# A change to a kernel

A Trainium2 kernel in raw Bass. Each change is traced through the code before it is run; then its result is given, and at the end why.

## The inputs

From the reference program:

~~~python
kernel_name = 'mk_early_fusion_embed_d1_tok_img1024_r4_9fd216'
~~~

The reference program's inputs, by name, type and shape:

~~~text
x: float32 [2, 1, 1024, 256]
x_txt: int32 [2, 32]
L0_tok_W1: float32 [256, 128]
L0_tok_b1: float32 [128]
L0_tok_W2: float32 [128, 1]
L0_tok_b2: float32 [1]
L0_txt_w: float32 [8000, 256]
L0_attn_Wq: float32 [256, 256]
L0_attn_bq: float32 [256]
L0_attn_Wk: float32 [256, 256]
L0_attn_bk: float32 [256]
L0_attn_Wv: float32 [256, 256]
L0_attn_bv: float32 [256]
L0_attn_Wo: float32 [256, 256]
L0_attn_bo: float32 [256]
L0_attn_orf: float32 [64, 16]
L0_ffn_U1: float32 [256, 64]
L0_ffn_V1: float32 [64, 1024]
L0_ffn_b1: float32 [1024]
L0_ffn_U2: float32 [1024, 64]
L0_ffn_V2: float32 [64, 256]
L0_ffn_b2: float32 [256]
~~~

## The kernel

This version passes the check below. Parts that the changes do not touch are left out, as marked.

~~~python
from contextlib import ExitStack
import concourse.bass as bass
from concourse import mybir
ALU = mybir.AluOpType
ACT = mybir.ActivationFunctionType
AX = mybir.AxisListType
F32 = mybir.dt.float32
F32R = mybir.dt.float32r
I32 = mybir.dt.int32
U32 = mybir.dt.uint32
P = 128
CHUNKS = 3
TILES = 3
BLK = 32
KERNEL_EPS = 1e-6
NORM_EPS = 1e-5
TOK_COLS = [("ident", 128), ("W1", 256), ("b1", 1), ("W2", 1), ("b2", 1)]
RAW_COLS = [("WkT", 512), ("WqT", 512), ("orf", 512), ("norm_block", 512), ("V1", 1024)]
ROW_COLS = [("WvT", 512), ("bv", 256), ("bo", 256), ("bk", 2), ("bq", 2)]
REST_COLS = [("norm_cols", 32), ("head_mask", 128), ("WoT", 512), ("U1", 256), ("U2", 512), ("V2", 256), ("b1f", 8), ("b2f", 256)]
def width(columns):
    return sum(n for _, n in columns)
def build(nc, x, ids_in_dram, emb, tok_w, raw_w, row_w, rest_w, out):
    B, _, X, D = x.shape
    TXT = ids_in_dram.shape[0]
    VOCAB = emb.shape[0]
    L = X + TXT
    N = L // CHUNKS
    ROWS = [P, P, N - 2 * P]
    TXT0 = ROWS[2] - TXT
    G = CHUNKS * TILES
    NC = B * CHUNKS
    KD = D // P
    DK, M = 16, 64
    HPH = P // DK
    PAIRS = D // DK // 2
    PPH = PAIRS // KD
    RANK, FF = 64, 1024
    FT = FF // P
    FORDER = [f // 2 + FT // 2 * (f % 2) for f in range(FT)]
    RING = 3
    NB = KD * N // BLK
    assert KD * P == D and 2 * M == P and PPH * 2 * DK == P and N <= 512 and 2 * RANK == P and N % BLK == 0
    ctx = ExitStack()
    with ctx:
        def sb(name, shape, dt=F32):
            return ctx.enter_context(nc.sbuf_tensor(name, shape, dt))
        def sem(name):
            return ctx.enter_context(nc.semaphore(name))
# ... lines 50 to 53 left out
        flat = work[:].rearrange("p c a n -> p (c a n)")
        def part(tile, columns, name):
            at = 0
            for n, wide in columns:
                if n == name:
                    return tile[:, at:at + wide]
                at += wide
        def halves(ap, k=KD):
            return ap.rearrange("p (k n) -> p k n", k=k)
        idn = part(tokw, TOK_COLS, "ident")
# ... lines 64 to 66 left out
        bvr, bor, bkc, bqc = (part(roww, ROW_COLS, n) for n in ("bv", "bo", "bk", "bq"))
        wo = halves(part(restw, REST_COLS, "WoT"))
        u1 = halves(part(restw, REST_COLS, "U1"))
        u2 = halves(part(restw, REST_COLS, "U2"), FT)
        v2, b1f, b2r, ncol, mask = (part(restw, REST_COLS, n) for n in ("V2", "b1f", "b2f", "norm_cols", "head_mask"))
        raw = flat[:, 0:width(RAW_COLS)]
        at = width(RAW_COLS)
        xh = flat[:, at:at + G * D].rearrange("p (g d) -> p g d", d=D)
        at += G * D
        xT = flat[:, at:at + 2 * KD * N].rearrange("p (s k n) -> p s k n", s=2, k=KD)
        at += 2 * KD * N
        hT = flat[:, at:at + 2 * TILES * P].rearrange("p (s n) -> p s n", s=2)
        at += 2 * TILES * P
        txt = flat[0:TXT, at:at + B * D].rearrange("p (b d) -> p b d", b=B)
        assert at + B * D <= CHUNKS * PAIRS * N
        wk = sb("wk", [P, 2, KD, D], F32R)
        wq = sb("wq", [P, 2, KD, D], F32R)
        orf = sb("orf", [P, 2, HPH * M], F32R)
        nblk = sb("nblk", [P, HPH * M], F32R)
        v1 = sb("v1", [P, 2, FF], F32R)
        ones = sb("ones", [P, 2 * DK])
# ... lines 88 to 90 left out
        ids = sb("ids", [TXT, B], I32)
        idf = sb("idf", [TXT, 4, B])
        idu = sb("idu", [TXT, B], U32)
        lg = sb("lg", [P, 6, G])
        hb = sb("hb", [P, B * G, D])
# ... lines 96 to 106 left out
        qs = sb("qs", [P, 2, KD, N], F32R)
        sq = sb("sq", [P, KD, N])
        qsq = sb("qsq", [P, 2, KD, N], F32R)
        knT = sb("knT", [P, N])
        kn = sb("kn", [P, TILES, KD, HPH])
        kphi = sb("kphi", [P, RING, KD, HPH * M])
        ksum = sb("ksum", [P, KD * HPH * M])
        kvm = sb("kvm", [P, 2 * KD, P])
        kvr = sb("kvr", [P, 2, 2 * KD])
        kvs = sb("kvs", [P, 2 * KD, P])
        rden = sb("rden", [P, KD, N])
        rec = sb("rec", [P, NB, 2])
        att = sb("att", [P, CHUNKS, KD, N])
        h2 = sb("h2", [P, G, D])
        den = [kphi[:, c].rearrange("p k m -> p (k m)")[:, 0:KD * N] for c in range(CHUNKS)]
        xln2T = sb("xln2T", [P, KD, N])
        pS = sb("pS", [P, 2, N], F32R)
        uT = sb("uT", [P, N])
        ps = ctx.enter_context(nc.psum_tensor("ps", [P, 8, 512], F32))
        ids_loaded, tok_in, raw_in, row_in, rest_in = (sem(n) for n in ("ids_loaded", "tok_in", "raw_in", "row_in", "rest_in"))
        x_in = [sem(f"x_in{c}") for c in range(CHUNKS)]
        txt_in, consts_set, pads_set = sem("txt_in"), sem("consts_set"), sem("pads_set")
        ids_safe, txt_gathered, txt_masked = sem("ids_safe"), sem("txt_gathered"), sem("txt_masked")
        hi_split, lo_split = sem("hi_split"), sem("lo_split")
        xT_turned, xT_ready = sem("xT_turned"), sem("xT_ready")
        tok_done, tanh_done, energy_done = sem("tok_done"), sem("tanh_done"), sem("energy_done")
        logit_ready, expw_done, h_ready = sem("logit_ready"), sem("expw_done"), sem("h_ready")
        var_ready, rstd_ready, xln_ready = sem("var_ready"), sem("rstd_ready"), sem("xln_ready")
        xlnT_turned, xlnT_ready = sem("xlnT_turned"), sem("xlnT_ready")
        v_done, v_ready, vsum_ready, hb_ready = sem("v_done"), sem("v_ready"), sem("vsum_ready"), sem("hb_ready")
# ... lines 137 to 140 left out
        kproj_done, karg_ready, kphi_ready = sem("kproj_done"), sem("karg_ready"), sem("kphi_ready")
# ... lines 142 to 152 left out
        ND_BANKS = [(2, 4), (6, 2), (4, 6)]
        KN_BANKS = [0, 4]
        WO_BANKS = [0, 4, 0]
        def tile_cols(t):
            return slice(t * P, t * P + ROWS[t])
        block = ctx.enter_context(nc.Block())
        @block.sync
        def _(sp):
            def load_x(c):
                b, cc = divmod(c, CHUNKS)
                t0 = cc * N
                sp.dma_start(xh[:, cc * TILES:cc * TILES + 2, :],
                             x[b, 0, t0:t0 + 2 * P, :].rearrange("(t p) d -> p t d", p=P)).then_inc(x_in[cc], 16)
                rows = ROWS[2] if cc < CHUNKS - 1 else TXT0
                sp.dma_start(xh[0:rows, cc * TILES + 2, :],
                             x[b, 0, t0 + 2 * P:t0 + 2 * P + rows, :]).then_inc(x_in[cc], 16)
            sp.dma_start(ids[:], ids_in_dram).then_inc(ids_loaded, 16)
            load_x(0)
            load_x(1)
            load_x(2)
            sp.dma_start(raw, raw_w).then_inc(raw_in, 16)
            def load_txt(b):
                sp.dma_start(xh[TXT0:TXT0 + TXT, G - 1, :], txt[:, b, :]).then_inc(txt_in, 16)
            sp.wait_ge(txt_masked, B)
            load_txt(0)
            for c in range(CHUNKS, NC):
                sp.wait_ge(xln_ready, c - CHUNKS + 1)
                sp.wait_ge(hb_ready, (c - CHUNKS + 1) * TILES)
                load_x(c)
            load_txt(1)
            with sp.Fori(0, B) as b:
                sp.wait_ge(kvall_done, b + 1)
                sp.dma_start(vs[0][:], vs[1][:]).then_inc(v_moved, 16)
                for c in range(CHUNKS):
                    t0 = c * N
                    sp.wait_ge(fin_ready, b * G + (c + 1) * TILES + 1)
                    sp.dma_start(out[b, t0:t0 + 2 * P, :].rearrange("(t p) d -> p t d", p=P),
                                 h2[:, c * TILES:c * TILES + 2, :]).then_inc(out_stored, 16)
                    sp.dma_start(out[b, t0 + 2 * P:t0 + N, :], h2[0:ROWS[2], c * TILES + 2, :]).then_inc(out_stored, 16)
            sp.wait_ge(out_stored, B * 16 * 2 * CHUNKS + 1)
            sp.wait_ge(v_moved, B * 16)
        @block.gpsimd
        def _(pool):
# ... lines 196 to 214 left out
            def sum_v(c):
                b, cc = divmod(c, CHUNKS)
                for t in range(TILES):
                    g = cc * TILES + t
                    pool.wait_ge(v_ready, c * TILES + t + 1)
                    if g >= 1:
                        r = ROWS[t]
                        a = vs[b][0:r, 0, :] if g == 1 else vs[b][0:r, G, :]
                        if g >= 2:
                            pool.wait_ge(vsum_ready, b * (G - 1) + g - 1)
                        nc.gpsimd.tensor_tensor(vs[b][0:r, G, :], a, vs[b][0:r, g, :], ALU.add).then_inc(vsum_ready, 1)
            def split_lo(dst, src, hi, n):
                pool.wait_ge(hi_split, n)
                nc.gpsimd.tensor_tensor(dst, src, hi.bitcast(F32), ALU.subtract).then_inc(lo_split, 1)
            for c in range(NC):
                cols = slice(c % CHUNKS * TILES, (c % CHUNKS + 1) * TILES)
                pool.wait_ge(var_ready, c + 1)
                nc.gpsimd.tensor_tensor(ve[:, cols], mv[:, cols, 1], neps[:], ALU.add).then_inc(pool_step, 1)
                steps[0] += 1
                pool.wait_ge(pool_step, steps[0])
                nc.gpsimd.tensor_tensor(rs[:, cols], ve[:, cols], mhalf[:], ALU.pow).then_inc(rstd_ready, 1)
                if c == 0:
                    pool.wait_ge(row_in, 16)
                for t in range(TILES):
                    g, r = c % CHUNKS * TILES + t, ROWS[t]
                    nc.gpsimd.tensor_tensor(hb[0:r, c * TILES + t, :], xh[0:r, g, :], bor[0:r, :], ALU.add).then_inc(hb_ready, 1)
                if c == 0:
                    split_lo(wk[:, 1], halves(part(raw, RAW_COLS, "WkT")), wk[:, 0], 1)
                if c == 1:
                    split_lo(wq[:, 1], halves(part(raw, RAW_COLS, "WqT")), wq[:, 0], 2)
                if c == 2:
                    split_lo(v1[:, 1], part(raw, RAW_COLS, "V1"), v1[:, 0], 5)
                if c >= 2:
                    sum_v(c - 2)
            sum_v(NC - 2)
            sum_v(NC - 1)
            pool.wait_ge(vsum_ready, B * (G - 1))
            FIRST = steps[0]
            with pool.Fori(0, B) as b:
                for g in range(1, G):
                    r = ROWS[g % TILES]
                    pool.wait_ge(kphi_ready, b * KD * G + KD * (g + 1))
                    if g == 1:
                        nc.gpsimd.tensor_tensor(ksum[:], kphi[:, 0].rearrange("p k m -> p (k m)"),
                                                kphi[:, 1].rearrange("p k m -> p (k m)"), ALU.add).then_inc(ksum_ready, 2)
                    else:
                        pool.wait_ge(ksum_ready, b * G + g)
                        nc.gpsimd.tensor_tensor(ksum[0:r, :], ksum[0:r, :], kphi[0:r, g % RING].rearrange("p k m -> p (k m)"),
                                                ALU.add).then_inc(ksum_ready, 1)
                steps[0] = 0
                def rstd2(c):
# ... lines 266 to 274 left out
                    power.then_inc(pool_step, 1)
                    nc.gpsimd.tensor_tensor(nm[:], zero[:], mv[:, cols, 0], ALU.subtract).then_inc(pool_step, 1)
                    steps[0] += 2
                    pool.wait_ge(pool_step, FIRST + b * (CHUNKS + 2) + steps[0])
                    nc.gpsimd.tensor_tensor(nmr[:], nm[:], rs[:, cols], ALU.mult).then_inc(rstd2_ready, 1)
                def add_b2(c):
                    pool.wait_ge(xln2_ready, b * CHUNKS + c + 1)
                    for t in range(TILES):
                        g, r = c * TILES + t, ROWS[t]
                        nc.gpsimd.tensor_tensor(h2[0:r, g, :], h2[0:r, g, :], b2r[0:r, :], ALU.add).then_inc(h2b_ready, 1)
                for c in range(CHUNKS):
                    rstd2(c)
                for c in range(CHUNKS):
                    add_b2(c)
        @block.scalar
        def _(act):
            act.dma_start(tokw[:], tok_w).then_inc(tok_in, 16)
            act.wait_ge(consts_set, 1)
            nc.scalar.activation(lg[:, 3, :], neps[:, 0:1].to_broadcast([P, G]), ACT.Exp)
            act.wait_ge(tok_in, 16)
            def split_hi(c):
                if c == 0:
                    act.wait_ge(raw_in, 16)
                    nc.scalar.activation(wk[:, 0], halves(part(raw, RAW_COLS, "WkT")), ACT.Copy).then_inc(hi_split, 1)
                if c == 1:
                    nc.scalar.activation(wq[:, 0], halves(part(raw, RAW_COLS, "WqT")), ACT.Copy).then_inc(hi_split, 1)
                if c == 2:
                    nc.scalar.activation(orf[:, 0], part(raw, RAW_COLS, "orf"), ACT.Copy, scale=float(DK) ** -0.25).then_inc(hi_split, 1)
                    nc.scalar.activation(nblk[:], part(raw, RAW_COLS, "norm_block"), ACT.Copy).then_inc(hi_split, 1)
                    nc.scalar.activation(v1[:, 0], part(raw, RAW_COLS, "V1"), ACT.Copy).then_inc(hi_split, 1)
            def turn_x(c):
                act.wait_ge(xT_turned, c + 1)
                if c >= 2:
                    act.wait_ge(tok_done, c - 1)
                nc.scalar.activation(xT[:, c % 2], ps[:, 0:KD, 0:N], ACT.Copy).then_inc(xT_ready, 1)
            def turn_xln(c):
                act.wait_ge(xlnT_turned, c + 1)
                nc.scalar.activation(xlnT[:, c], ps[:, 6:8, 0:N], ACT.Copy).then_inc(xlnT_ready, 1)
            turn_x(0)
            for c in range(NC):
# ... lines 315 to 318 left out
                if c == 0:
                    act.dma_start(roww[:], row_w).then_inc(row_in, 16)
                if c == 2:
                    act.dma_start(restw[:], rest_w).then_inc(rest_in, 16)
                if c + 1 < NC:
                    turn_x(c + 1)
                act.wait_ge(logit_ready, c + 1)
                cols = slice(c % CHUNKS * TILES, (c % CHUNKS + 1) * TILES)
                nc.scalar.activation(lg[:, 3, cols], lg[:, 2, cols], ACT.Exp).then_inc(expw_done, 1)
                split_hi(c)
                if c >= 1:
                    turn_xln(c - 1)
            def keys(b, c, hh):
                act.wait_ge(k_done, (b * CHUNKS + c) * KD + hh + 1)
                if c >= 1:
                    act.wait_ge(kproj_done, (b * CHUNKS + c) * TILES * KD)
                    act.wait_ge(qsq_ready, (b * CHUNKS + c) * KD)
                nc.scalar.activation(ks[:, 0, hh, :], ps[:, 2 + hh, 0:N], ACT.Identity, bias=bkc[:, hh:hh + 1])
                nc.scalar.activation(sq[:, hh, :], ps[:, 2 + hh, 0:N], ACT.Square, bias=bkc[:, hh:hh + 1]).then_inc(ksq_ready, 1)
            def queries(b, c, hh):
                act.wait_ge(q_done, (b * CHUNKS + c) * KD + hh + 1)
                if c >= 1:
                    act.wait_ge(qproj_done, (b * CHUNKS + c - 1) * PAIRS + (hh + 1) * PPH)
                act.wait_ge(kn_done, b * CHUNKS + c + 1)
                nc.scalar.activation(qs[:, 0, hh, :], ps[:, 2 + hh, 0:N], ACT.Identity, bias=bqc[:, hh:hh + 1])
                nc.scalar.activation(sq[:, hh, :], ps[:, 2 + hh, 0:N], ACT.Square, bias=bqc[:, hh:hh + 1]).then_inc(qsq_made, 1)
            def norms(b, c, bank=KN_BANKS[1]):
                act.wait_ge(kn_done, b * CHUNKS + c + 1)
                nc.scalar.activation(knT[0:KD * BLK, :], ps[0:KD * BLK, bank, 0:N], ACT.Copy).then_inc(knT_ready, 1)
# ... lines 348 to 356 left out
                def exp_k(c, t):
                    g = c * TILES + t
                    for hh in range(KD):
                        act.wait_ge(karg_ready, (b * G + g) * KD + hh + 1)
                        nc.scalar.activation(kphi[0:ROWS[t], g % RING, hh, :], kphi[0:ROWS[t], g % RING, hh, :],
                                             ACT.Exp).then_inc(kphi_ready, 1)
                def exp_q(c, p):
                    act.wait_ge(qproj_done, (b * CHUNKS + c) * PAIRS + p + 1)
                    nc.scalar.activation(work[:, c, p, :], ps[:, p % 2, 0:N], ACT.Exp).then_inc(qphi_ready, 1)
                def normaliser(c, hh):
                    act.wait_ge(nd_done, (b * CHUNKS + c) * KD + hh + 1)
                    bank = ND_BANKS[c][hh]
                    nc.scalar.activation(den[c][:, hh * N:(hh + 1) * N], ps[:, bank + 1, 0:N], ACT.Identity,
                                         bias=kvr[:, 1, KD + hh:KD + hh + 1]).then_inc(den_ready, 1)
                    nc.scalar.activation(att[:, c, hh, :], ps[:, bank, 0:N], ACT.Identity,
                                         bias=kvr[:, 1, hh:hh + 1]).then_inc(nd_ready, 1)
                def normalise_first():
                    act.wait_ge(rstd2_ready, b * CHUNKS + 1)
                    for t in range(TILES):
                        ins = nc.scalar.activation(xln[0:ROWS[t], 0, t, :], h2[0:ROWS[t], t, :], ACT.Identity,
                                                   scale=rs[0:ROWS[t], t:t + 1], bias=nmr[0:ROWS[t], t:t + 1])
                    ins.then_inc(xln2_ready, 1)
                def turn_xln2(c):
                    act.wait_ge(xln2T_turned, b * CHUNKS + c + 1)
                    nc.scalar.activation(xln2T[:], ps[:, 2:4, 0:N], ACT.Copy).then_inc(xln2T_ready, 1)
                def low_rank(c):
                    act.wait_ge(p_done, b * CHUNKS + c + 1)
                    nc.scalar.activation(pS[:, c % 2, :], ps[:, 2, 0:N], ACT.Copy).then_inc(phi_ready, 1)
                def gelu(c, i):
                    act.wait_ge(ff_done, (b * CHUNKS + c) * FT + i + 1)
                    nc.scalar.activation(work[:, c, i, :], ps[:, 4 + i % 4, 0:N], ACT.Gelu_apprx_tanh,
                                         bias=b1f[:, FORDER[i]:FORDER[i] + 1]).then_inc(gelu_ready, 1)
# ... lines 389 to 440 left out
        DVE_FIRST, DVE_STEPS = 44, 37
        @block.vector
        def _(dve):
            steps, base = [0], [0]
            def then(ins):
                ins.then_inc(dve_step, 1)
                steps[0] += 1
                dve.wait_ge(dve_step, base[0] + steps[0])
            def first(ins):
                ins.then_inc(dve_step, 1)
                steps[0] += 1
            def after_first():
                dve.wait_ge(dve_step, base[0] + steps[0])
            def two_tiles(bank):
                return ps[:, bank, :].rearrange("p (t d) -> p t d", t=2)
            def twice(row):
                return row.rearrange("p (o d) -> p o d", o=1).to_broadcast([P, 2, D])
            f, c0, ok, le = (idf[:, i, :] for i in range(4))
            dve.wait_ge(ids_loaded, 16)
            then(nc.vector.tensor_copy(f, ids[:]))
            then(nc.vector.tensor_scalar(c0, f, 0.0, float(VOCAB - 1), ALU.max, ALU.min))
# ... lines 462 to 465 left out
            dve.wait_ge(txt_gathered, 16 * B)
            for i in range(B):
                nc.vector.tensor_scalar(txt[:, i, :], txt[:, i, :], ok[:, i:i + 1], None, ALU.mult).then_inc(txt_masked, 1)
            dve.wait_ge(tok_in, 16)
            dve.wait_ge(consts_set, 1)
            def token_weights(c):
                cc = c % CHUNKS
                cols = slice(cc * TILES, (cc + 1) * TILES)
                if c >= 1:
                    dve.wait_ge(rstd_ready, c)
                if c >= 3:
                    dve.wait_ge(xlnT_turned, c - 2)
                def between(t):
                    return normalise_tile(xh, (c - 1) % CHUNKS, (c - 1) % 2, t) if c >= 1 else None
                dve.wait_ge(energy_done, c + 1)
                first(nc.vector.tensor_scalar(lg[:, 0, cols], ps[:, 3, cols], b2c, None, ALU.add))
                between(0)
                after_first()
                one = lg[:, 0, cols].rearrange("p (t o) -> p t o", o=1)
                first(nc.vector.tensor_reduce(lg[:, 1, cols], one, AX.X, ALU.max))
                between(1)
                after_first()
                nc.vector.tensor_tensor(lg[:, 2, cols], lg[:, 0, cols], lg[:, 1, cols], ALU.subtract).then_inc(logit_ready, 1)
                last = between(2)
                if c >= 1:
                    last.then_inc(xln_ready, 1)
                dve.wait_ge(expw_done, c + 1)
                then(nc.vector.tensor_reduce(lg[:, 4, cols], lg[:, 3, cols].rearrange("p (t o) -> p t o", o=1), AX.X, ALU.add))
                then(nc.vector.reciprocal(lg[:, 4, cols], lg[:, 4, cols]))
                then(nc.vector.tensor_tensor(lg[:, 5, cols], lg[:, 3, cols], lg[:, 4, cols], ALU.mult))
                if cc == CHUNKS - 1:
                    then(nc.vector.memset(lg[TXT0:TXT0 + TXT, 5, G - 1:G], 1.0))
                for t in range(TILES):
                    g, r = cc * TILES + t, ROWS[t]
                    ins = nc.vector.tensor_scalar(xh[0:r, g, :], xh[0:r, g, :], lg[0:r, 5, g:g + 1], None, ALU.mult)
                ins.then_inc(h_ready, 1)
                dve.wait_ge(h_ready, c + 1)
            def statistics(src, c):
                for t in range(TILES):
                    g, r = c * TILES + t, ROWS[t]
                    ins = nc.vector.bn_stats(st[0:r, g, :], src[0:r, g, :])
                then(ins)
                nc.vector.memset(mv[ROWS[2]:P, c * TILES + 2, :], 1.0)
                for t in range(TILES):
                    g, r = c * TILES + t, ROWS[t]
                    ins = nc.vector.bn_aggr(mv[0:r, g, :], st[0:r, g, :])
                return ins
            def normalise_tile(src, c, slot, t):
                g, r = c * TILES + t, ROWS[t]
                return nc.vector.tensor_scalar(xln[0:r, slot, t, :], src[0:r, g, :], mv[0:r, g, 0:1], rs[0:r, g:g + 1],
                                               ALU.subtract, ALU.mult)
            def normalise(src, c, slot):
                for t in range(TILES):
                    ins = normalise_tile(src, c, slot, t)
                return ins
            def values(c):
                b, cc = divmod(c, CHUNKS)
                g, r = cc * TILES, ROWS[2]
                dve.wait_ge(v_done, c * TILES + 2)
                nc.vector.tensor_tensor(vs[b][:, g:g + 2, :], two_tiles(4), twice(bvr), ALU.add).then_inc(v_ready, 2)
                dve.wait_ge(v_done, (c + 1) * TILES)
                nc.vector.tensor_tensor(vs[b][0:r, g + 2, :], ps[0:r, 5, 0:D], bvr[0:r, :], ALU.add).then_inc(v_ready, 1)
            def split_x(b, c):
                if c == 0:
                    dve.wait_ge(xlnT_ready, 1)
                else:
                    dve.wait_ge(q_done, (b * CHUNKS + c) * KD)
                src = xlnT[:, bass.ds(b * CHUNKS + c, 1)].rearrange("p o k n -> p (o k n)")
                hi, lo = (xs[:, i].rearrange("p k n -> p (k n)") for i in range(2))
                then(nc.vector.tensor_scalar(hi, src, 1.0, None, ALU.mult))
                nc.vector.tensor_tensor(lo, src, hi.bitcast(F32), ALU.subtract).then_inc(xs_ready, 1)
            for c in range(NC):
                token_weights(c)
                statistics(xh, c % CHUNKS).then_inc(var_ready, 1)
                if c == 2:
                    dve.wait_ge(row_in, 16)
                    dve.wait_ge(pads_set, B)
                if c >= 2:
                    values(c - 2)
                if c == 3:
                    dve.wait_ge(hi_split, 3)
                    nc.vector.scalar_tensor_tensor(out=orf[:, 1], in0=part(raw, RAW_COLS, "orf"), scalar=float(DK) ** -0.25,
                                                   in1=orf[:, 0].bitcast(F32), op0=ALU.mult, op1=ALU.subtract).then_inc(lo_split, 1)
                if c == NC - 2:
                    split_x(0, 0)
            def keys(b, c, hh):
                dve.wait_ge(ksq_ready, (b * CHUNKS + c) * KD + hh + 1)
                nc.vector.scalar_tensor_tensor(out=ks[:, 1, hh, :], in0=ps[:, 2 + hh, 0:N], scalar=bkc[:, hh:hh + 1],
                                               in1=ks[:, 0, hh, :].bitcast(F32), op0=ALU.add, op1=ALU.subtract).then_inc(k_ready, 1)
            def queries(b, c, hh):
                dve.wait_ge(qsq_made, (b * CHUNKS + c) * KD + hh + 1)
                nc.vector.scalar_tensor_tensor(out=qs[:, 1, hh, :], in0=ps[:, 2 + hh, 0:N], scalar=bqc[:, hh:hh + 1],
                                               in1=qs[:, 0, hh, :].bitcast(F32), op0=ALU.add, op1=ALU.subtract).then_inc(q_ready, 1)
                then(nc.vector.tensor_copy(qsq[:, 0, hh, :], sq[:, hh, :]))
                nc.vector.tensor_tensor(qsq[:, 1, hh, :], sq[:, hh, :], qsq[:, 0, hh, :].bitcast(F32),
                                        ALU.subtract).then_inc(qsq_ready, 1)
            def norms(b, c, bank=KN_BANKS[1]):
                dve.wait_ge(kn_turned, b * CHUNKS + c + 1)
                turned = ps[:, bank + 1, 0:TILES * P].rearrange("p (t k j) -> p t k j", t=TILES, j=BLK)
                nc.vector.tensor_copy(kn[:, 0:2], turned[:, 0:2, 0:KD, 0:HPH])
                nc.vector.tensor_copy(kn[0:ROWS[2], 2], turned[0:ROWS[2], 2, 0:KD, 0:HPH]).then_inc(kn_ready, 1)
            keys(0, 0, 0)
            dve.wait_ge(rstd_ready, NC)
            dve.wait_ge(xlnT_turned, NC - 2)
            normalise(xh, CHUNKS - 1, (NC - 1) % 2).then_inc(xln_ready, 1)
            keys(0, 0, 1)
            values(NC - 2)
            norms(0, 0, KN_BANKS[0])
            queries(0, 0, 0)
            values(NC - 1)
            assert steps[0] == DVE_FIRST, steps[0]
            nc.vector.memset(kvr[:], 0.0).then_inc(fin_ready, 1)
            dve.wait_ge(rest_in, 16)
            with dve.Fori(0, B) as b:
                base[0] = DVE_FIRST + b * DVE_STEPS
                steps[0] = 0
                def exponents(c, t):
                    g, r = c * TILES + t, ROWS[t]
                    if t == 0:
                        dve.wait_ge(kn_ready, b * CHUNKS + c + 1)
                    for hh in range(KD):
                        dve.wait_ge(kproj_done, (b * G + g) * KD + hh + 1)
                        if g >= RING:
                            dve.wait_ge(kv_done, b * G + g - RING + 1)
                            dve.wait_ge(ksum_ready, b * G + g - RING + 1)
                        nrm = kn[0:r, t, hh, :].rearrange("p (i o) -> p i o", o=1)
                        nc.vector.tensor_tensor(kphi[0:r, g % RING, hh, :].rearrange("p (i m) -> p i m", m=M),
                                                ps[0:r, 4 + hh, :].rearrange("p (i m) -> p i m", m=M),
                                                nrm.to_broadcast([r, HPH, M]), ALU.subtract).then_inc(karg_ready, 1)
                for c in range(CHUNKS):
                    exponents(c, 0)
# ... lines 597 to 620 left out
                    def of(hh):
                        dve.wait_ge(dve_step, base[0] + halves_done[hh])
                    def done(hh, ins):
                        ins.then_inc(dve_step, 1)
                        steps[0] += 1
                        halves_done[hh] = steps[0]
# ... lines 627 to 649 left out
                def residual(c):
                    g, r = c * TILES, ROWS[2]
                    dve.wait_ge(wo_done, b * G + g + 2)
                    if g == 0:
                        dve.wait_ge(out_stored, b * 16 * 2 * CHUNKS + 1)
                    nc.vector.tensor_tensor(h2[:, g:g + 2, :], two_tiles(WO_BANKS[c]), hb[:, bass.ds(b * G + g, 2), :], ALU.add).then_inc(h2_ready, 2)
                    dve.wait_ge(wo_done, b * G + g + 3)
                    hb_g = hb[0:r, bass.ds(b * G + g + 2, 1), :].rearrange("p o d -> p (o d)")
                    nc.vector.tensor_tensor(h2[0:r, g + 2, :], ps[0:r, WO_BANKS[c] + 1, 0:D], hb_g, ALU.add).then_inc(h2_ready, 1)
                    dve.wait_ge(h2_ready, b * G + (c + 1) * TILES)
                    statistics(h2, c).then_inc(var2_ready, 1)
                def normalise_h2(c):
                    dve.wait_ge(rstd2_ready, b * CHUNKS + c + 1)
                    if c >= 2:
                        dve.wait_ge(xln2T_turned, b * CHUNKS + c - 1)
                    normalise(h2, c, c % 2).then_inc(xln2_ready, 1)
                def low_rank(c):
                    dve.wait_ge(phi_ready, b * CHUNKS + c + 1)
                    up = slice(RANK, P)
                    nc.vector.tensor_tensor(pS[up, c % 2, :], ps[up, 2, 0:N], pS[up, c % 2, :].bitcast(F32),
                                            ALU.subtract).then_inc(p_ready, 1)
                def low_result(c):
                    dve.wait_ge(u_done, b * CHUNKS + c + 1)
                    nc.vector.tensor_copy(uT[:], ps[:, 1, 0:N]).then_inc(u_ready, 1)
                def result(c):
                    dve.wait_ge(h2b_ready, b * G + (c + 1) * TILES)
                    g, r = c * TILES, ROWS[2]
                    dve.wait_ge(y_done, b * G + g + 2)
                    nc.vector.tensor_tensor(h2[:, g:g + 2, :], two_tiles(0), h2[:, g:g + 2, :], ALU.add).then_inc(fin_ready, 2)
                    dve.wait_ge(y_done, b * G + g + 3)
                    nc.vector.tensor_tensor(h2[0:r, g + 2, :], ps[0:r, 1, 0:D], h2[0:r, g + 2, :], ALU.add).then_inc(fin_ready, 1)
# ... lines 681 to 704 left out
        def _(pe):
            def mm3(dst, a, b, cols_a, cols_b, start=True, stop=True):
                nc.tensor.matmul(dst, a(1, cols_a), b(0, cols_b), start=start, stop=False)
                nc.tensor.matmul(dst, a(0, cols_a), b(1, cols_b), start=False, stop=False)
                return nc.tensor.matmul(dst, a(0, cols_a), b(0, cols_b), start=False, stop=stop)
            def row_tile(t, bank):
                return ps[0:ROWS[t], bank + t // 2, t % 2 * D:(t % 2 + 1) * D]
            pe.wait_ge(tok_in, 16)
            pe.wait_ge(consts_set, 1)
            def turn_x(c):
                cc = c % CHUNKS
                pe.wait_ge(x_in[cc], 32 * (c // CHUNKS) + 32)
                if cc == CHUNKS - 1:
                    pe.wait_ge(txt_in, 16 * (c // CHUNKS) + 16)
                if c >= 1:
                    pe.wait_ge(xT_ready, c)
                for k in range(KD):
                    for t in range(TILES):
                        g, r = cc * TILES + t, ROWS[t]
                        ins = nc.tensor.transpose(ps[:, k, tile_cols(t)], xh[0:r, g, k * P:(k + 1) * P], idn[0:r, 0:r])
                ins.then_inc(xT_turned, 1)
            def turn_xln(c):
                pe.wait_ge(xln_ready, c + 1)
                if c >= 1:
                    pe.wait_ge(xlnT_ready, c)
                for k in range(KD):
                    for t in range(TILES):
                        r = ROWS[t]
                        ins = nc.tensor.transpose(ps[:, 6 + k, tile_cols(t)], xln[0:r, c % 2, t, k * P:(k + 1) * P], idn[0:r, 0:r])
                ins.then_inc(xlnT_turned, 1)
            def values(c):
                pe.wait_ge(xlnT_ready, c + 1)
                if c == 0:
                    pe.wait_ge(row_in, 16)
                    pe.wait_ge(pads_set, B)
                if c >= 1:
                    pe.wait_ge(v_ready, c * TILES)
                for t in range(TILES):
                    r = ROWS[t]
                    for k in range(KD):
                        ins = nc.tensor.matmul(row_tile(t, 4), xlnT[:, c, k, tile_cols(t)], wv[:, k, :],
                                               start=k == 0, stop=k == KD - 1)
                    ins.then_inc(v_done, 1)
            turn_x(0)
            for c in range(NC):
                pe.wait_ge(xT_ready, c + 1)
                if c >= 1:
                    pe.wait_ge(tanh_done, c)
                for k in range(KD):
                    ins = nc.tensor.matmul(ps[:, 2, 0:N], w1[:, k, :], xT[:, c % 2, k, :], start=k == 0, stop=k == KD - 1)
                ins.then_inc(tok_done, 1)
                if c + 1 < NC:
                    turn_x(c + 1)
                pe.wait_ge(tanh_done, c + 1)
                if c >= 1:
                    pe.wait_ge(logit_ready, c)
                for t in range(TILES):
                    g = c % CHUNKS * TILES + t
                    ins = nc.tensor.matmul(ps[:, 3, g:g + 1], hT[:, c % 2, t * P:(t + 1) * P], w2, start=True, stop=True)
                ins.then_inc(energy_done, 1)
                if c >= 2:
                    values(c - 2)
                if c >= 1:
                    turn_xln(c - 1)
            def keys(b, c, hh):
                pe.wait_ge(xs_ready, b * CHUNKS + c + 1)
                if c >= 1:
                    pe.wait_ge(q_ready, (b * CHUNKS + c - 1) * KD + hh + 1)
                for k in range(KD):
                    ins = mm3(ps[:, 2 + hh, 0:N], lambda i, s: wk[:, i, k, s], lambda i, s: xs[:, i, k, s],
                              slice(hh * P, (hh + 1) * P), slice(0, N), k == 0, k == KD - 1)
                ins.then_inc(k_done, 1)
            def queries(b, c, hh):
                pe.wait_ge(k_ready, (b * CHUNKS + c) * KD + hh + 1)
                for k in range(KD):
                    ins = mm3(ps[:, 2 + hh, 0:N], lambda i, s: wq[:, i, k, s], lambda i, s: xs[:, i, k, s],
                              slice(hh * P, (hh + 1) * P), slice(0, N), k == 0, k == KD - 1)
                ins.then_inc(q_done, 1)
            def norms(b, c, bank=KN_BANKS[1]):
                pe.wait_ge(ksq_ready, (b * CHUNKS + c + 1) * KD)
                if c >= 1:
                    pe.wait_ge(karg_ready, (b * CHUNKS + c) * TILES * KD - 1)
                for hh in range(KD):
                    ins = nc.tensor.matmul(ps[hh * BLK:(hh + 1) * BLK, bank, 0:N], ncol, sq[:, hh, :], start=True, stop=True,
                                           tile_position=(0, hh * BLK))
                ins.then_inc(kn_done, 1)
            def turn_norms(b, c, bank=KN_BANKS[1]):
                pe.wait_ge(knT_ready, b * CHUNKS + c + 1)
                if c >= 1:
                    pe.wait_ge(karg_ready, (b * CHUNKS + c) * TILES * KD)
                for t in range(TILES):
                    ins = nc.tensor.transpose(ps[0:ROWS[t], bank + 1, t * P:(t + 1) * P], knT[:, tile_cols(t)], idn)
                ins.then_inc(kn_turned, 1)
# ... lines 798 to 814 left out
                def kproj(c, t):
                    g, r = c * TILES + t, ROWS[t]
                    if t == 0:
                        pe.wait_ge(k_ready, (b * CHUNKS + c + 1) * KD)
                    for hh in range(KD):
                        if t == 0:
                            pe.wait_ge(kn_ready, b * CHUNKS + c + 1)
                        else:
                            pe.wait_ge(karg_ready, (b * G + g - 1) * KD + hh + 1)
                        mm3(ps[0:r, 4 + hh, :], lambda i, s: ks[:, i, hh, s], lambda i, s: orf[:, i, s],
                            tile_cols(t), slice(0, HPH * M)).then_inc(kproj_done, 1)
                def qproj(c, p):
                    hh, j = divmod(p, PPH)
                    if p == 0:
                        pe.wait_ge(fin_ready, b * G + 1)
                    if c > 0 or p >= 2:
                        pe.wait_ge(qphi_ready, (b * CHUNKS + c) * PAIRS + p - 1)
                    pe.wait_ge(q_ready, (b * CHUNKS + c) * KD + hh + 1)
                    s = slice(j * P, (j + 1) * P)
                    mm3(ps[:, p % 2, 0:N], lambda i, s: orf[:, i, s], lambda i, s: qs[:, i, hh, s], s, slice(0, N), True, False)
                    pe.wait_ge(qsq_ready, (b * CHUNKS + c) * KD + hh + 1)
                    nc.tensor.matmul(ps[:, p % 2, 0:N], nblk[:, s], qsq[:, 1, hh, :], start=False, stop=False)
                    nc.tensor.matmul(ps[:, p % 2, 0:N], nblk[:, s], qsq[:, 0, hh, :], start=False, stop=True).then_inc(qproj_done, 1)
                def kv(c, t):
                    g, r = c * TILES + t, ROWS[t]
                    pe.wait_ge(kphi_ready, (b * G + g + 1) * KD)
                    for p in range(PAIRS):
                        hh, j = divmod(p, PPH)
                        ins = nc.tensor.matmul(ps[BLK * j:BLK * (j + 1), 6 + hh, 0:P], vs[0][0:r, g, BLK * p:BLK * (p + 1)],
                                               kphi[0:r, g % RING, hh, j * P:(j + 1) * P], start=g == 0, stop=False,
                                               tile_position=(0, BLK * j), skip_group_check=True)
                    ins.then_inc(kv_done, 1)
                def kv_sums():
                    pe.wait_ge(ksum_ready, (b + 1) * G)
                    for p in range(PAIRS):
                        hh, j = divmod(p, PPH)
                        nc.tensor.matmul(ps[BLK * j:BLK * (j + 1), 6 + hh, 0:P], vs[0][:, G, BLK * p:BLK * (p + 1)], epsm[:],
                                         start=False, stop=True, tile_position=(0, BLK * j), skip_group_check=True)
                    for p in range(PAIRS):
                        hh, j = divmod(p, PPH)
                        ins = nc.tensor.matmul(ps[BLK * j:BLK * (j + 1), 6 + hh, P:2 * P], ones[:], ksum[:, p * P:(p + 1) * P],
                                               start=False, stop=True, tile_position=(0, BLK * j), skip_group_check=True)
                    ins.then_inc(kvall_done, 1)
                def kv_turn():
                    pe.wait_ge(kvm_ready, b + 1)
                    pe.wait_ge(q_ready, (b + 1) * CHUNKS * KD)
                    for i in range(2 * KD):
                        ins = nc.tensor.transpose(ps[:, 2, i * P:(i + 1) * P], kvm[:, i, :], idn)
                    ins.then_inc(kvT_turned, 1)
# ... lines 864 to 890 left out
                def turn_xln2(c):
                    pe.wait_ge(xln2_ready, b * CHUNKS + c + 1)
                    if c == 0:
                        pe.wait_ge(nd_ready, b * CHUNKS * KD + 4)
                    else:
                        pe.wait_ge(p_ready, b * CHUNKS + c)
                    for k in range(KD):
                        for t in range(TILES):
                            r = ROWS[t]
                            ins = nc.tensor.transpose(ps[:, 2 + k, tile_cols(t)], xln[0:r, c % 2, t, k * P:(k + 1) * P], idn[0:r, 0:r])
                    ins.then_inc(xln2T_turned, 1)
                def down_in(c):
                    pe.wait_ge(xln2T_ready, b * CHUNKS + c + 1)
                    for k in range(KD):
                        ins = nc.tensor.matmul(ps[:, 2, 0:N], u1[:, k, :], xln2T[:, k, :], start=k == 0, stop=k == KD - 1)
                    ins.then_inc(p_done, 1)
                def up(c, i):
                    if i == 0:
                        pe.wait_ge(p_ready, b * CHUNKS + c + 1)
                    if c == 0 and i < 4:
                        pe.wait_ge(h2_ready, b * G + 2 * TILES)
                    else:
                        pe.wait_ge(gelu_ready, (b * CHUNKS + c) * FT + i - 3)
                    f = FORDER[i]
                    nc.tensor.matmul(ps[:, 4 + i % 4, 0:N], v1[:, 1, f * P:(f + 1) * P], pS[:, c % 2, :], start=True, stop=False)
                    nc.tensor.matmul(ps[:, 4 + i % 4, 0:N], v1[:, 0, f * P:(f + 1) * P], pS[:, c % 2, :], start=False,
                                     stop=True).then_inc(ff_done, 1)
                def down(c, i):
                    if i == 0:
                        if c == 0:
                            pe.wait_ge(h2_ready, (b + 1) * G)
                        else:
                            pe.wait_ge(fin_ready, b * G + c * TILES + 1)
                    pe.wait_ge(gelu_ready, (b * CHUNKS + c) * FT + i + 1)
                    side = i % 2
                    ins = nc.tensor.matmul(ps[RANK * side:RANK * (side + 1), 1, 0:N], u2[:, FORDER[i], :], work[:, c, i, :],
                                           start=i < 2, stop=i >= FT - 2, tile_position=(0, RANK * side))
                    if i == FT - 1:
                        ins.then_inc(u_done, 1)
                def up_out(c):
                    pe.wait_ge(u_ready, b * CHUNKS + c + 1)
                    for t in range(TILES):
                        nc.tensor.matmul(row_tile(t, 0), uT[:, tile_cols(t)], v2, start=True, stop=True).then_inc(y_done, 1)
# ... lines 934 to 1014 left out
_OUT = ((2, 1056, 256), "float32")
def kernel(**inputs):
# ... lines 1017 to 1020 left out
    DK, M = 16, 64
    def tall(a):
        return a.reshape(-1, 128, a.shape[1]).transpose(1, 0, 2).reshape(128, -1)
    def same_rows(a):
        return np.broadcast_to(a[None, :], (128, a.shape[0]))
    def columns(a):
        return a.reshape(-1, 128).T
# ... lines 1028 to 1034 left out
    packed = {
# ... lines 1036 to 1042 left out
        "head_mask": (np.tile(pair, (4, 1)) / M).astype(np.float32),
# ... lines 1044 to 1047 left out
    def pack(columns_of):
        return np.concatenate([packed[n] for n, _ in columns_of], axis=1)
# ... lines 1050 to 1053 left out
    for name, a in host.items():
        a = np.ascontiguousarray(a)
        arrays[f"in_{name}"] = a
        args.append(nc.dram_tensor(f"in_{name}", a.shape, mybir.dt.from_np(a.dtype), kind="ExternalInput").ap())
    args.append(nc.dram_tensor("out_0", _OUT[0], mybir.dt.float32, kind="ExternalOutput").ap())
# ... lines 1059 to 1062 left out
~~~

## The check

Each version is built for the chip and then run in the instruction-level simulator with its race detector on. The run must end, and the outputs must be finite and agree with the reference within bounds. A version can fail by a data race, a semaphore race, a deadlock, NaN or inf, wrong values, a read of memory that it has not written, or a refusal by the build. The simulator fills memory that was never written with NaN and refuses most reads of bytes that still belong to an earlier tile. The race detector takes semaphore waits and drains, with what follows from them, as order. Queue order serves between TensorE's matmuls and transposes, except in the row-tile case below; on another engine it does not order a compute instruction's write after an earlier compute instruction's read, whatever the distance. It also counts as data races, when nothing orders them, two engines on one PSUM bank and 32-partition quadrant, reads included; two matmuls from different row tiles of one tiling mode into one bank and quadrant; and two Pool instructions in which different Q7 cores both read or both write the same 16 partitions, the cores being counted from each operand's start partition. A wait on an engine's compute instruction covers its earlier compute instructions. Most reads of SBUF or PSUM bytes last written under another tensor's name are refused, padding included.

## Change 1, to the kernel above

~~~diff
--- before.py
+++ after.py
@@ -71,14 +71,13 @@
         v2, b1f, b2r, ncol, mask = (part(restw, REST_COLS, n) for n in ("V2", "b1f", "b2f", "norm_cols", "head_mask"))
         raw = flat[:, 0:width(RAW_COLS)]
         at = width(RAW_COLS)
-        xh = flat[:, at:at + G * D].rearrange("p (g d) -> p g d", d=D)
+        x0 = flat[:, at:at + G * D].rearrange("p (g d) -> p g d", d=D)
         at += G * D
         xT = flat[:, at:at + 2 * KD * N].rearrange("p (s k n) -> p s k n", s=2, k=KD)
         at += 2 * KD * N
         hT = flat[:, at:at + 2 * TILES * P].rearrange("p (s n) -> p s n", s=2)
         at += 2 * TILES * P
-        txt = flat[0:TXT, at:at + B * D].rearrange("p (b d) -> p b d", b=B)
-        assert at + B * D <= CHUNKS * PAIRS * N
+        assert at <= CHUNKS * PAIRS * N
         wk = sb("wk", [P, 2, KD, D], F32R)
         wq = sb("wq", [P, 2, KD, D], F32R)
         orf = sb("orf", [P, 2, HPH * M], F32R)
@@ -110,6 +109,10 @@
         knT = sb("knT", [P, N])
         kn = sb("kn", [P, TILES, KD, HPH])
         kphi = sb("kphi", [P, RING, KD, HPH * M])
+        kflat = kphi[:].rearrange("p g k m -> p (g k m)")
+        xh = [x0, kflat[:, 0:G * D].rearrange("p (g d) -> p g d", d=D)]
+        assert (G + B) * D <= RING * KD * HPH * M
+        txt = kflat[0:TXT, G * D:(G + B) * D].rearrange("p (b d) -> p b d", b=B)
         ksum = sb("ksum", [P, KD * HPH * M])
         kvm = sb("kvm", [P, 2 * KD, P])
         kvr = sb("kvr", [P, 2, 2 * KD])
@@ -124,8 +127,9 @@
         uT = sb("uT", [P, N])
         ps = ctx.enter_context(nc.psum_tensor("ps", [P, 8, 512], F32))
         ids_loaded, tok_in, raw_in, row_in, rest_in = (sem(n) for n in ("ids_loaded", "tok_in", "raw_in", "row_in", "rest_in"))
-        x_in = [sem(f"x_in{c}") for c in range(CHUNKS)]
-        txt_in, consts_set, pads_set = sem("txt_in"), sem("consts_set"), sem("pads_set")
+        txt_in = [sem(f"txt_in{b}") for b in range(B)]
+        x_in = [sem(f"x_in{c}") for c in range(NC)]
+        consts_set, pads_set = sem("consts_set"), sem("pads_set")
         ids_safe, txt_gathered, txt_masked = sem("ids_safe"), sem("txt_gathered"), sem("txt_masked")
         hi_split, lo_split = sem("hi_split"), sem("lo_split")
         xT_turned, xT_ready = sem("xT_turned"), sem("xT_ready")
@@ -161,23 +165,20 @@
             def load_x(c):
                 b, cc = divmod(c, CHUNKS)
                 t0 = cc * N
-                sp.dma_start(xh[:, cc * TILES:cc * TILES + 2, :],
-                             x[b, 0, t0:t0 + 2 * P, :].rearrange("(t p) d -> p t d", p=P)).then_inc(x_in[cc], 16)
+                sp.dma_start(xh[b][:, cc * TILES:cc * TILES + 2, :],
+                             x[b, 0, t0:t0 + 2 * P, :].rearrange("(t p) d -> p t d", p=P)).then_inc(x_in[c], 16)
                 rows = ROWS[2] if cc < CHUNKS - 1 else TXT0
-                sp.dma_start(xh[0:rows, cc * TILES + 2, :],
-                             x[b, 0, t0 + 2 * P:t0 + 2 * P + rows, :]).then_inc(x_in[cc], 16)
-            sp.dma_start(ids[:], ids_in_dram).then_inc(ids_loaded, 16)
+                sp.dma_start(xh[b][0:rows, cc * TILES + 2, :],
+                             x[b, 0, t0 + 2 * P:t0 + 2 * P + rows, :]).then_inc(x_in[c], 16)
             load_x(0)
             load_x(1)
             load_x(2)
-            sp.dma_start(raw, raw_w).then_inc(raw_in, 16)
             def load_txt(b):
-                sp.dma_start(xh[TXT0:TXT0 + TXT, G - 1, :], txt[:, b, :]).then_inc(txt_in, 16)
+                sp.dma_start(xh[b][TXT0:TXT0 + TXT, G - 1, :], txt[:, b, :]).then_inc(txt_in[b], 16)
             sp.wait_ge(txt_masked, B)
             load_txt(0)
+            sp.dma_start(raw, raw_w).then_inc(raw_in, 16)
             for c in range(CHUNKS, NC):
-                sp.wait_ge(xln_ready, c - CHUNKS + 1)
-                sp.wait_ge(hb_ready, (c - CHUNKS + 1) * TILES)
                 load_x(c)
             load_txt(1)
             with sp.Fori(0, B) as b:
@@ -237,12 +238,12 @@
                     pool.wait_ge(row_in, 16)
                 for t in range(TILES):
                     g, r = c % CHUNKS * TILES + t, ROWS[t]
-                    nc.gpsimd.tensor_tensor(hb[0:r, c * TILES + t, :], xh[0:r, g, :], bor[0:r, :], ALU.add).then_inc(hb_ready, 1)
-                if c == 0:
+                    nc.gpsimd.tensor_tensor(hb[0:r, c * TILES + t, :], xh[c // CHUNKS][0:r, g, :], bor[0:r, :], ALU.add).then_inc(hb_ready, 1)
+                if c == 1:
                     split_lo(wk[:, 1], halves(part(raw, RAW_COLS, "WkT")), wk[:, 0], 1)
-                if c == 1:
+                if c == 2:
                     split_lo(wq[:, 1], halves(part(raw, RAW_COLS, "WqT")), wq[:, 0], 2)
-                if c == 2:
+                if c == 3:
                     split_lo(v1[:, 1], part(raw, RAW_COLS, "V1"), v1[:, 0], 5)
                 if c >= 2:
                     sum_v(c - 2)
@@ -289,16 +290,17 @@
         @block.scalar
         def _(act):
             act.dma_start(tokw[:], tok_w).then_inc(tok_in, 16)
+            act.dma_start(ids[:], ids_in_dram).then_inc(ids_loaded, 16)
             act.wait_ge(consts_set, 1)
             nc.scalar.activation(lg[:, 3, :], neps[:, 0:1].to_broadcast([P, G]), ACT.Exp)
             act.wait_ge(tok_in, 16)
             def split_hi(c):
-                if c == 0:
+                if c == 1:
                     act.wait_ge(raw_in, 16)
                     nc.scalar.activation(wk[:, 0], halves(part(raw, RAW_COLS, "WkT")), ACT.Copy).then_inc(hi_split, 1)
-                if c == 1:
+                if c == 2:
                     nc.scalar.activation(wq[:, 0], halves(part(raw, RAW_COLS, "WqT")), ACT.Copy).then_inc(hi_split, 1)
-                if c == 2:
+                if c == 3:
                     nc.scalar.activation(orf[:, 0], part(raw, RAW_COLS, "orf"), ACT.Copy, scale=float(DK) ** -0.25).then_inc(hi_split, 1)
                     nc.scalar.activation(nblk[:], part(raw, RAW_COLS, "norm_block"), ACT.Copy).then_inc(hi_split, 1)
                     nc.scalar.activation(v1[:, 0], part(raw, RAW_COLS, "V1"), ACT.Copy).then_inc(hi_split, 1)
@@ -322,11 +324,13 @@
                     act.dma_start(restw[:], rest_w).then_inc(rest_in, 16)
                 if c + 1 < NC:
                     turn_x(c + 1)
+                if c == 2:
+                    turn_xln(0)
                 act.wait_ge(logit_ready, c + 1)
                 cols = slice(c % CHUNKS * TILES, (c % CHUNKS + 1) * TILES)
                 nc.scalar.activation(lg[:, 3, cols], lg[:, 2, cols], ACT.Exp).then_inc(expw_done, 1)
                 split_hi(c)
-                if c >= 1:
+                if c >= 2:
                     turn_xln(c - 1)
             def keys(b, c, hh):
                 act.wait_ge(k_done, (b * CHUNKS + c) * KD + hh + 1)
@@ -469,14 +473,14 @@
             dve.wait_ge(tok_in, 16)
             dve.wait_ge(consts_set, 1)
             def token_weights(c):
-                cc = c % CHUNKS
+                cc, xc = c % CHUNKS, xh[c // CHUNKS]
                 cols = slice(cc * TILES, (cc + 1) * TILES)
                 if c >= 1:
                     dve.wait_ge(rstd_ready, c)
                 if c >= 3:
                     dve.wait_ge(xlnT_turned, c - 2)
                 def between(t):
-                    return normalise_tile(xh, (c - 1) % CHUNKS, (c - 1) % 2, t) if c >= 1 else None
+                    return normalise_tile(xh[(c - 1) // CHUNKS], (c - 1) % CHUNKS, (c - 1) % 2, t) if c >= 1 else None
                 dve.wait_ge(energy_done, c + 1)
                 first(nc.vector.tensor_scalar(lg[:, 0, cols], ps[:, 3, cols], b2c, None, ALU.add))
                 between(0)
@@ -497,7 +501,7 @@
                     then(nc.vector.memset(lg[TXT0:TXT0 + TXT, 5, G - 1:G], 1.0))
                 for t in range(TILES):
                     g, r = cc * TILES + t, ROWS[t]
-                    ins = nc.vector.tensor_scalar(xh[0:r, g, :], xh[0:r, g, :], lg[0:r, 5, g:g + 1], None, ALU.mult)
+                    ins = nc.vector.tensor_scalar(xc[0:r, g, :], xc[0:r, g, :], lg[0:r, 5, g:g + 1], None, ALU.mult)
                 ins.then_inc(h_ready, 1)
                 dve.wait_ge(h_ready, c + 1)
             def statistics(src, c):
@@ -536,17 +540,16 @@
                 nc.vector.tensor_tensor(lo, src, hi.bitcast(F32), ALU.subtract).then_inc(xs_ready, 1)
             for c in range(NC):
                 token_weights(c)
-                statistics(xh, c % CHUNKS).then_inc(var_ready, 1)
+                statistics(xh[c // CHUNKS], c % CHUNKS).then_inc(var_ready, 1)
                 if c == 2:
                     dve.wait_ge(row_in, 16)
                     dve.wait_ge(pads_set, B)
                 if c >= 2:
                     values(c - 2)
-                if c == 3:
+                if c == NC - 2:
                     dve.wait_ge(hi_split, 3)
                     nc.vector.scalar_tensor_tensor(out=orf[:, 1], in0=part(raw, RAW_COLS, "orf"), scalar=float(DK) ** -0.25,
                                                    in1=orf[:, 0].bitcast(F32), op0=ALU.mult, op1=ALU.subtract).then_inc(lo_split, 1)
-                if c == NC - 2:
                     split_x(0, 0)
             def keys(b, c, hh):
                 dve.wait_ge(ksq_ready, (b * CHUNKS + c) * KD + hh + 1)
@@ -567,7 +570,7 @@
             keys(0, 0, 0)
             dve.wait_ge(rstd_ready, NC)
             dve.wait_ge(xlnT_turned, NC - 2)
-            normalise(xh, CHUNKS - 1, (NC - 1) % 2).then_inc(xln_ready, 1)
+            normalise(xh[B - 1], CHUNKS - 1, (NC - 1) % 2).then_inc(xln_ready, 1)
             keys(0, 0, 1)
             values(NC - 2)
             norms(0, 0, KN_BANKS[0])
@@ -713,15 +716,15 @@
             pe.wait_ge(consts_set, 1)
             def turn_x(c):
                 cc = c % CHUNKS
-                pe.wait_ge(x_in[cc], 32 * (c // CHUNKS) + 32)
+                pe.wait_ge(x_in[c], 32)
                 if cc == CHUNKS - 1:
-                    pe.wait_ge(txt_in, 16 * (c // CHUNKS) + 16)
+                    pe.wait_ge(txt_in[c // CHUNKS], 16)
                 if c >= 1:
                     pe.wait_ge(xT_ready, c)
                 for k in range(KD):
                     for t in range(TILES):
                         g, r = cc * TILES + t, ROWS[t]
-                        ins = nc.tensor.transpose(ps[:, k, tile_cols(t)], xh[0:r, g, k * P:(k + 1) * P], idn[0:r, 0:r])
+                        ins = nc.tensor.transpose(ps[:, k, tile_cols(t)], xh[c // CHUNKS][0:r, g, k * P:(k + 1) * P], idn[0:r, 0:r])
                 ins.then_inc(xT_turned, 1)
             def turn_xln(c):
                 pe.wait_ge(xln_ready, c + 1)
@@ -755,6 +758,8 @@
                 ins.then_inc(tok_done, 1)
                 if c + 1 < NC:
                     turn_x(c + 1)
+                if c == 2:
+                    turn_xln(0)
                 pe.wait_ge(tanh_done, c + 1)
                 if c >= 1:
                     pe.wait_ge(logit_ready, c)
@@ -764,7 +769,7 @@
                 ins.then_inc(energy_done, 1)
                 if c >= 2:
                     values(c - 2)
-                if c >= 1:
+                if c >= 2:
                     turn_xln(c - 1)
             def keys(b, c, hh):
                 pe.wait_ge(xs_ready, b * CHUNKS + c + 1)
~~~

### Trace

1. The diff, hunk by hunk.
- `xh` inside `work` becomes `x0`; `txt` leaves `work`; the assert is shortened.
- `kflat` is a flat view of `kphi`. `xh = [x0, kflat[:, 0:G*D]...]`, and `txt` sits at `kflat[0:TXT, G*D:(G+B)*D]`.
- `txt_in` is now one semaphore per batch, and `x_in` one per chunk (6).
- Sync: the `ids` load moves to the scalar queue, `raw` is loaded after `load_txt(0)`, and the waits on `xln_ready` and `hb_ready` before `load_x(3..5)` go.
- Pool: `hb` reads `xh[c // CHUNKS]`; the `split_lo` calls move one chunk later.
- Scalar: `split_hi` moves one chunk later; `turn_xln(0)` moves to the middle of c=2.
- Vector: `xh` is picked by batch; the `orf` low split moves from c=3 to c=4.
- TensorE: `turn_x` waits on the new semaphores; `turn_xln(0)` moves to c=2.

2. Sizes. The output has 1056 rows, so N=352, ROWS=[128,128,96], G=9, D=256, KD=2. The text offset is `TXT0 = 96 - TXT`. `work` holds 3·8·352=8448 columns. raw ends at 3072, x0 at 5376, xT at 6784, hT at 7552, so the assert holds. `kphi` holds 3·2·512=3072 columns; (9+2)·256=2816 fits. Both views keep the tensor name `kphi`, so no byte is read under another name. No SBUF grows.

3. Does moving `raw` behind `txt_masked` make a cycle? `txt_masked` comes from Vector at its start, after `ids_loaded` and the gather. ACT issues the `ids` DMA before any wait. `raw_in` is first waited in `split_hi(1)`, after ACT's exponent for c=1. Nothing before `txt_masked` needs `raw`. No cycle.

4. Does the moved `turn_xln(0)` deadlock? On TensorE at c=2 it waits `xln_ready` 1, made by `token_weights(1)`, which needs `energy_done` 2, issued at c=1. ACT takes it after `turn_x(3)`, whose `xT_turned` 4 TensorE gives just before `turn_xln(0)`. Then `values(0)` at c=2 needs `xlnT_ready` 1, and ACT supplies it before waiting `logit_ready` 3. `turn_xln(1)` follows with `xln_ready` 2 from `token_weights(2)`. At c=5 nothing changes. The queues agree.

5. Can different increments meet one `lo_split` wait? Pool makes wk at c=1, wq at c=2, v1 at c=3; Vector makes orf at c=4. `token_weights(4)` waits `rstd_ready` 4, given by Pool at c=3 after wk and wq. So counts 1 and 2 are still Pool's own, as before with c=3 and `rstd_ready` 3. TensorE's waits on `lo_split` are not printed. Vector's `hi_split` 3 is ACT's `orf`, in `split_hi(3)`, ahead of c=4. Closed on the printed lines.

6. Loads of batch 1. `load_x(3..5)` write fresh columns of `kphi` and need no earlier reader. `load_txt(1)` writes the partitions from TXT0 that `load_x(5)` does not reach. `x_in[c]` reaches 32 only with both DMAs complete; each `txt_in[b]` has one DMA. TensorE waits the full counts before transposing.

7. Column reuse at c=3 (`mv`, `rs`, `lg`): Vector's reads of chunk 0's `mv` lie before `xln_ready` 1, and `token_weights(3)` waits `xlnT_turned` 1. Pool's rewrite of `rs` waits `var_ready` 4. These no longer lean on the removed sync waits.

8. Now `kphi` gets its own writer. `exponents(c, t)` writes `kphi[0:r, g % RING, hh, :]`. Slot s covers columns 1024s to 1024s+1023. xh[1] tiles 0-3 lie in slot 0, tiles 4-7 in slot 1, tile 8 and `txt` in slot 2. Who reads xh[1], and is each reader ordered before the first write of its slot?
- TensorE: the transposes precede `values(5)` on its queue, and Vector waits `v_done` 18 in `values(NC - 1)` before the loop.
- Vector itself: the reads in `normalise(xh[B - 1], ...)` feed `xln_ready` 6; `turn_xln(5)` waits for it, then `xlnT_ready` 6, `values(5)` and `v_done` 18. The write-after-read has a semaphore chain.
- The `txt` DMAs: `turn_x` waits `txt_in[1]`, which TensorE passes before `v_done` 18. Ordered.
- Pool's `hb` adds are left.

9. Pool's order at c=5 is: wait `var_ready` 6; `ve`; `rs` with `.then_inc(rstd_ready, 1)`; then the three `hb` adds reading `xh[1][0:r, g, :]` for g=6, 7, 8. Vector's `dve.wait_ge(rstd_ready, NC)` covers Pool up to `rstd_ready` 6, so the `hb` adds of c=3 and c=4 are covered. Those of c=5 come after it and are not.

10. Does anything else bring those three adds before the writes? For b=0, g=1, hh=1 Vector writes columns 1536 to 2047, exactly tiles 6 and 7. For g=2, hh=0 it writes 2048 to 2559, which contains tile 8. The waits printed before them are `kn_ready` (Vector's own), `kproj_done` (TensorE) and, only `if g >= RING`, `ksum_ready`. With RING=3, g=1 and g=2 skip the last.

11. Chains through TensorE: `kproj(0,1)` waits `k_ready`, `kn_ready` and `karg_ready`, all Vector's. Earlier TensorE work waits `v_ready`, `xlnT_ready`, `pads_set` and `knT_ready`; none is Pool after `rstd_ready` 6. A wait on `lo_split` reaches at most Pool's c=3. ACT's `exp` waits `karg_ready`, and `keys`, `queries` and `norms` wait on TensorE and Vector counts. Pool's `vsum_ready` is waited only by Pool in the printed lines.

12. Could `ksum_ready` come early by another path? Its first increment needs `kphi_ready` 4, which needs both halves of g=1 written and exponentiated. So it necessarily comes after the g=1 write in question. The printed waits on `hb_ready` were sync's, and the change removes them; the last of those asked for 9, so even they never covered chunk 5's adds (16 to 18). In the old layout xh lay in `work`, overwritten by `exp_q` only from c=1 on, so slots 1 and 2 had no such reader.

13. Unseen: lines 597 to 620 of Vector, 798 to 814 of TensorE and 348 to 356 of ACT. They hold the calls of `exponents(0,1)` and `exponents(0,2)`, and could hold another wait. No printed line orders the pair, and the old code had no visible need of one. The Trainium skill's architecture page says engines run in parallel and synchronise only through semaphores, so time elapsed between the two is no order.

14. Weighing. Loads, text, queue order, split counts and column reuse all close. The one opening is Pool's `hb` read of xh[1] tiles 6, 7 and 8 against Vector's write of `kphi` slots 1 and 2 at b=0. It is an unordered read and write of the same SBUF bytes on every schedule, whatever the timing. The forecast is a data race, first at `exponents(0, 1)` with hh=1; if late in time, Pool's `hb` could also take wrong values.

Verdict before the run: it fails with a data race (chance of passing: 17 in 100).

### Result

The version failed with a data race.

~~~text
RaceCondition: Single-core race (core 0)
WRITE(kphi) without proper synchronization with prior op READ(kphi) which is Pool instruction #60, but this WRITE is only synchronized with Pool instructions through #59.
Prior Instruction I-215 :  PL TensorTensor out=[dt.float32@hb_set+3840:[[4608, 128], [1, 256]]] in=[dt.float32@kphi_set+1536:[[3072, 128], [1, 256]], dt.float32@roww_set+768:[[1028, 128], [1, 256]]] op=AluOpType.add  update:S[hb_ready]++1
Current Instruction I-1163 : DVE TensorTensor wait:S[kproj_done]>=R[DVE_tmp_1160] out=[dt.float32@kphi_set+1536:[[3072, 128], [1, 512]]] in=[dt.float32@ps_set+2560:[[4096, 128], [1, 512]], dt.float32@kn_set+24:[[48, 128], [1, 8], [0, 64]]] op=AluOpType.subtract  update:S[karg_ready]++1
~~~

## Trying a fix

Steps 9 and 10 found it. Pool #60 is chunk 5's first `hb` add: `hb` 3840 = 15·256, `kphi` 1536 = tile 6. I-1163 is `exponents(0, 1)`, `hh=1`. Vector needs `hb_ready` 18 once, before its loop, covering tiles 7 and 8 too.

~~~diff
--- before.py
+++ after.py
@@ -580,4 +580,5 @@
             nc.vector.memset(kvr[:], 0.0).then_inc(fin_ready, 1)
             dve.wait_ge(rest_in, 16)
+            dve.wait_ge(hb_ready, NC * TILES)
             with dve.Fori(0, B) as b:
                 base[0] = DVE_FIRST + b * DVE_STEPS
~~~

`NC * TILES` is 18, the full count of `hb_ready`, so every Pool read of `xh` precedes Vector's first `kphi` write and, through `karg_ready`, the scalar engine's. Pool's chunk 5 adds need `var_ready` 6, `row_in` and earlier `v_ready` counts, all given before this wait, so no cycle appears. No memory is added. What remains is a second fault in left-out lines, such as a `lo_split` wait; the printed chains make that unlikely. Chance of passing: 88 in 100.

The patched version passed the check.

The run confirms that the printed wait removes the reported race and that the check finds no second fault; the patched version was not run on a chip. The list of what the chunk 5 adds need leaves out `ids_safe`, `hi_split` 5 and Pool's own counts. Vector's earlier wait for `rstd_ready` 6 already shows that Pool has passed them, and no wait stands between the last `pow` and the adds. The patch cures the fault. It gives up the overlap of Pool's last `hb` adds with the loop's g=0 writes, since `rstd_ready` 6 already covers slot 0's readers. A wait ahead of g=1 in `exponents` would keep that overlap.

## Why change 1 failed

The deciding rule is the check's: a wait on an engine's compute instruction covers its earlier compute instructions and nothing later. `rstd_ready` 6 is raised by `pow`, ahead of the c=5 adds. In the version before the change `xh` lay in `work`, so these adds read no `kphi` bytes.

A chip is exposed too: the architecture page of the Trainium skill calls unsynchronised concurrent access to one memory a real hazard. A late add would put exponent arguments, or their exponentials, into `hb`, which `residual` adds to the output. How often that would happen was not run.

The trace in hindsight. The forecast was right, and steps 9 and 10 decided it. One list is short: step 10's "The waits printed before them are `kn_ready` (Vector's own), `kproj_done` (TensorE) and, only `if g >= RING`, `ksum_ready`" leaves out `kv_done`, under the same guard; g=1 and g=2 skip both. Step 11 is also wrong that `kproj(0,1)` waits `k_ready` and `kn_ready`: both waits stand under `if t == 0`, so for t=1 it waits only `karg_ready`; since all three are Vector's, the conclusion holds. Step 8's order leans on calls of `values(5)` and `turn_xln(5)` that are not printed; the patched version's pass bears that order out. The result settles step 13's doubt for tile 6: no unseen line orders that add. Tile 8 against slot 2 is likely the same race, though the message does not name it; the wait for 18 covers it.

To carry over. When a buffer is moved into memory that another engine reuses later, list every reader of the old contents and check that a wait covers the last one on each engine; a semaphore raised just before those reads on the reader's queue does not.
